# A change to a kernel

A Trainium2 kernel in Tile for eight cores. Each change is traced through the code before it is run; then its result is given, and at the end why.

## The inputs

From the reference program:

~~~python
kernel_name = 'mk_sandwich_d1_jaxref_r8_e15035'
~~~

The reference program's inputs, by name, type and shape, before any split over the cores:

~~~text
L0_attn_x: bfloat16 [4, 1024, 128]
L0_attn_wq: bfloat16 [1024, 128]
L0_attn_wk: bfloat16 [1024, 128]
L0_attn_wv: bfloat16 [1024, 128]
L0_attn_wo: bfloat16 [128, 1024]
L0_ffn_lin0_w: bfloat16 [128, 128]
L0_ffn_lin0_b: bfloat16 [128]
L0_ffn_swi1_w1: bfloat16 [128, 128]
L0_ffn_swi1_b1: bfloat16 [128]
L0_ffn_swi1_w2: bfloat16 [128, 128]
L0_ffn_swi1_b2: bfloat16 [128]
L0_ffn_gate_w: bfloat16 [8, 128]
L0_ffn_exp_w1: bfloat16 [8, 128, 128]
L0_ffn_exp_w3: bfloat16 [8, 128, 128]
L0_ffn_exp_w2: bfloat16 [8, 128, 128]
L0_ffn_sh_w1: bfloat16 [128, 256]
L0_ffn_sh_w3: bfloat16 [128, 256]
L0_ffn_sh_w2: bfloat16 [256, 128]
L0_ffn_lin1_w: bfloat16 [128, 128]
L0_ffn_lin1_b: bfloat16 [128]
L0_ffn_swi2_w1: bfloat16 [128, 128]
L0_ffn_swi2_b1: bfloat16 [128]
L0_ffn_swi2_w2: bfloat16 [128, 128]
L0_ffn_swi2_b2: bfloat16 [128]
~~~

## The kernel

This version passes the check below. Parts that the changes do not touch are left out, as marked.

~~~python
import numpy as np
import ml_dtypes
import concourse.bass as bass
from concourse import mybir
BF = mybir.dt.bfloat16
F32 = mybir.dt.float32
ALU = mybir.AluOpType
ACTF = mybir.ActivationFunctionType
GROUP = [list(range(8))]
PSUM = bass.MemoryType.PSUM
EPS = 1e-5
def input_shard_spec():
# ... lines 13 to 19 left out
def _tables():
    T, hd = 1024, 64
    inv = (1.0 / 10000.0 ** (np.arange(0, hd, 2, dtype=np.float32) / hd)).astype(np.float32)
    fr = np.outer(np.arange(T, dtype=np.float32), inv)
    cos = np.cos(fr).T.astype(np.float32)
    sin = np.sin(fr).T.astype(np.float32)
    cos = np.tile(cos, (4, 1)).astype(ml_dtypes.bfloat16)
    sin = np.tile(sin, (4, 1)).astype(ml_dtypes.bfloat16)
    ident = np.eye(128, dtype=np.float32)
    perm = np.zeros((128, 128), np.float32)
    for p in range(128):
# ... lines 31 to 37 stand in the diff
    "add": [1, 1] + [0] * 14,
    "vp": [0] * 8,
    "ot": [0] * 12,
# ... lines 41 to 46 stand in the diff
        self.pool, self.shape, self.dt, self.name = pool, shape, dt, name
        self.tag, self.bufs, self.real, self.avail = tag, bufs, real, avail
        self.writer = None
        self.readers = []
        self.pending = 0
        self.slotted = False
    def __getitem__(self, idx):
        if self.real is None:
# ... lines 55 to 59 left out
            self.real = self.pool.tile(list(self.shape), self.dt, name=self.name, **kw)
        return self.real[idx]
class Plan:
    GAP = {"PE": 190.0, "DVE": 150.0, "ACT": 200.0, "POOL": 120.0, "CC": 100.0}
# ... lines 64 to 74 stand in the diff
            if t.writer is not None:
                o["deps"].add(t.writer)
            o["deps"].update(t.readers)
        o["deps"].discard(o["n"])
        for t in o["r"]:
            t.readers.append(o["n"])
        for t in o["w"]:
            t.writer, t.readers = o["n"], []
        for t in set(o["r"] + o["w"]):
            t.pending += 1
        self.ops.append(o)
        return o["n"]
    def schedule(self):
        ops = self.ops
# ... lines 89 to 109 left out
        order = []
        mode = 0
        while len(order) < len(ops):
            best = None
            for e in engines:
                cand = []
                for o in ready[e]:
                    t = max(t_ready[o["n"]], free[e]) + (108.0 if e == "PE" and o["mode"] != mode else 0.0)
                    ok = True
                    for x in o["w"]:
                        if x.tag and not x.slotted and x.real is None:
                            heap = slots.setdefault(x.tag, [0.0] * x.bufs)
                            if not heap:
                                ok = False
                                break
                            t = max(t, min(heap))
# ... lines 126 to 132 stand in the diff
                        best = (key, o)
            assert best is not None, "no instruction can start"
            (t, _), o = best
            e = o["eng"]
            ready[e].remove(o)
            for x in o["w"]:
                if x.tag and not x.slotted and x.real is None:
                    x.slotted = True
                    slots[x.tag].remove(min(slots[x.tag]))
            o["start"], o["end"] = t, t + o["dur"]
            if e == "PE":
                mode = o["mode"]
            free[e] = o["end"]
            for x in set(o["r"] + o["w"]):
                x.pending -= 1
                x.last = max(getattr(x, "last", 0.0), o["end"] + self.GAP[e])
                if not x.pending and x.slotted:
                    slots[x.tag].append(x.last)
            order.append(o)
            for u in users[o["n"]]:
# ... lines 153 to 159 stand in the diff
    return 68 + 1.042 * n
def dv2(n):
    return 68 + 0.521 * n
def ac(n):
    return 52 + 0.833 * n
def kernel(tc, ins, outs):
# ... lines 166 to 172 left out
    consts_d = nc.inline_tensor(consts_np, "const_tab")
    plan = Plan()
    plan.rank = K["rank"][3]
    op = plan.op
    sb = tc.tile_pool(name="sb", bufs=1)
    wk_pool = tc.tile_pool(name="wk", bufs=2)
    ps = tc.tile_pool(name="ps", bufs=2, space=PSUM)
    with sb as sb, wk_pool as wk, ps as ps:
        def S_tile():
            return LTile(ps, [128, 2, 512], F32, "S", tag="S", bufs=2)
        def O_tile(shape=(128, 512), dt=F32):
            return LTile(ps, list(shape), dt, "O", tag="O", bufs=4)
        def SB(shape, dt, name):
            return LTile(sb, shape, dt, name)
        def WK(shape, dt, name, bufs, tag=None):
            return LTile(wk, shape, dt, name, tag=tag or name, bufs=bufs)
        def loaded(shape, dt, name, avail):
            t = sb.tile(list(shape), dt, name=name)
            return LTile(sb, shape, dt, name, real=t, avail=avail)
        x_h = [loaded([128, 4, 128], BF, f"x_h{h}", 2200 + 3300 * h) for h in range(2)]
        wraw = {nm: loaded([128, 4, 128], BF, nm + "_raw", av)
                for nm, av in (("wk", 2600), ("wq", 3900), ("wv", 5000))}
        def xload(h):
            nc.sync.dma_start(out=x_h[h][:],
                              in_=xin[0, 512 * h:512 * h + 512, :].rearrange("(p n) d -> p n d", n=4))
# ... lines 198 to 203 stand in the diff
        sinH = [loaded([128, 512], BF, f"sin{h}", 4400 + 2000 * h) for h in range(2)]
        xload(0)
        wload("wk", nc.scalar)
        nc.sync.dma_start(out=con1[:], in_=consts_d[:, 0:256])
        wload("wq", nc.sync)
        nc.sync.dma_start(out=sinH[0][:], in_=sin_d[:, 0:512])
        nc.sync.dma_start(out=cosH[0][:], in_=cos_d[:, 0:512])
        wload("wv", nc.sync)
# ... lines 212 to 217 stand in the diff
        nc.sync.dma_start(out=wo_raw[:], in_=ins["L0_attn_wo"][:, :])
        fw = {}
        for nm in ("lin0_w", "swi1_w1", "swi1_w2", "lin1_w", "swi2_w1", "swi2_w2"):
            w = sb.tile([128, 128], BF, name=nm)
            nc.sync.dma_start(out=w[:], in_=ins["L0_ffn_" + nm][:, :])
            fw[nm] = w
        for nm in ("exp_w1", "exp_w3", "exp_w2"):
            w = sb.tile([128, 8, 128], BF, name=nm)
            nc.sync.dma_start(out=w[:], in_=ins["L0_ffn_" + nm][:, :, :].rearrange("e d h -> d e h"))
            fw[nm] = w
        for nm in ("sh_w1", "sh_w3"):
            w = sb.tile([128, 256], BF, name=nm)
            nc.sync.dma_start(out=w[:], in_=ins["L0_ffn_" + nm][:, :])
            fw[nm] = w
# ... lines 232 to 237 left out
        for i, nm in enumerate(("lin0_b", "swi1_b1", "swi1_b2", "lin1_b")):
            nc.sync.dma_start(out=bias_bf[i:i + 1, :], in_=ins["L0_ffn_" + nm][:].rearrange("(o d) -> o d", o=1))
        biasB = sb.tile([128, 2, 128], BF, name="biasB")
        for i, nm in enumerate(("swi2_b1", "swi2_b2")):
            nc.sync.dma_start(out=biasB[:, i, :], in_=ins["L0_ffn_" + nm][:].partition_broadcast(128))
        inv128 = sb.tile([128, 128], BF, name="inv128")
        neghalf = sb.tile([128, 8], F32, name="neghalf")
        nc.gpsimd.memset(neghalf[:], -0.5)
        Vr = sb.tile([128, 8, 8, 65], BF, name="V")
        nc.gpsimd.memset(Vr[:, :, :, 64:65], 1.0)
        Vt = [LTile(None, None, None, None, real=Vr) for n in range(8)]
# ... lines 249 to 254 left out
        def transpose(o, i):
            nc.tensor.transpose(o, i, ident)
        xn = [[SB([128, 128], BF, f"xn{h}_{n}") for n in range(4)] for h in range(2)]
        xnT = [SB([128, 512], BF, f"xnT{h}") for h in range(2)]
        def ln_half(h):
            st = [SB([128, 6], F32, f"st{h}_{n}") for n in range(4)]
            mv = [SB([128, 2, 2], F32, f"mv{h}{g}") for g in range(2)]
            std = [SB([128, 2], F32, f"std{h}{g}") for g in range(2)]
            rstd = [SB([128, 2], F32, f"rstd{h}{g}") for g in range(2)]
            for g in range(2):
                for n in (2 * g, 2 * g + 1):
                    op("DVE", 202, [x_h[h]], [st[n]], lambda n=n: nc.vector.bn_stats(st[n][:], x_h[h][:, n, :]))
                def aggr(g=g):
                    for n in range(2):
                        nc.vector.bn_aggr(mv[g][:, n, :], st[2 * g + n][:])
                op("DVE", 150, st[2 * g:2 * g + 2], [mv[g]], aggr)
                op("POOL", 178, [mv[g]], [std[g]], lambda g=g: nc.gpsimd.tensor_scalar(
                    std[g][:], mv[g][:, :, 1], EPS, None, ALU.add))
# ... lines 273 to 281 stand in the diff
            op("DVE", 598, [tp], [xnT[h]], lambda: nc.vector.tensor_copy(
                xnT[h][:].rearrange("c (p n) -> c n p", n=4), tp[:]))
        wT = {}
        def wprep(nm):
            for kind in (("R", "T") if nm != "wv" else ("T",)):
                t = SB([128, 512], BF, nm + kind)
                tp = O_tile([128, 4, 128], F32 if kind == "R" else BF)
                def mm(tp=tp, kind=kind):
                    for j in range(4):
                        if kind == "R":
                            nc.tensor.matmul(tp[:, j, :], wraw[nm][:, j, :], perm, start=True, stop=True)
                        else:
                            transpose(tp[:, j, :], wraw[nm][:, j, :])
                op("PE", 320, [wraw[nm], con1], [tp], mm)
                op("ACT", 478, [tp], [t], lambda t=t, tp=tp: nc.scalar.copy(
                    t[:].rearrange("c (p n) -> c n p", n=4), tp[:]))
# ... lines 298 to 304 stand in the diff
            t1 = WK([128, 512], BF, "t1", 3)
            t2 = WK([128, 512], BF, "t2", 3)
            cs, sn, xt = cosH[h], sinH[h], xnT[h]
            wr, wt = wT[nm + "R"], wT[nm + "T"]
            op("PE", 263, [wr, xt], [b], lambda: nc.tensor.matmul(
                b[:], wr[:, 128 * p:128 * p + 128], xt[:], start=True, stop=True))
            op("PE", 263, [wt, xt], [a], lambda: nc.tensor.matmul(
                a[:], wt[:, 128 * p:128 * p + 128], xt[:], start=True, stop=True))
            if act_b:
# ... lines 314 to 320 stand in the diff
            if add_eng == "DVE":
                op("DVE", 335, [t1, t2], [d], lambda: nc.vector.tensor_tensor(d[:], t1[:], t2[:], ALU.add))
            else:
                op("POOL", 1105, [t1, t2], [d], lambda: nc.gpsimd.tensor_tensor(d[:], t1[:], t2[:], ALU.add))
        def vproj(n):
            a = O_tile()
            xt = xnT[n // 4]
            o = 128 * (n % 4)
            op("PE", 263, [xt, wT["wvT"]], [a], lambda: nc.tensor.matmul(
                a[:], xt[:, o:o + 128], wT["wvT"][:], start=True, stop=True))
            if K["vp"][n]:
                op("DVE", 602, [a], [Vt[n]], lambda: nc.vector.tensor_copy(
                    Vr[:, n, :, 0:64], a[:].rearrange("p (h d) -> p h d", h=8)))
            else:
                op("ACT", 478, [a], [Vt[n]], lambda: nc.scalar.copy(
                    Vr[:, n, :, 0:64], a[:].rearrange("p (h d) -> p h d", h=8)))
        CH = [(0, 512), (512, 256), (768, 256)]
        rl_all = sb.tile([128, 64], F32, name="rl_all")
        woT = SB([128, 4, 128], BF, "woT")
        Pt = {}
        def score_groups(q0, w):
            blocks = [(kb, q0, w) for kb in range(q0 // 128)]
            blocks += [(q0 // 128 + j, q0 + 128 * j, w - 128 * j) for j in range(w // 128)]
            groups = []
            for kb, qs, n in blocks:
                for g in groups:
                    used = g[-1][0] + g[-1][3]
                    if used + n <= 512:
                        g.append((used, kb, qs, n))
                        break
                else:
                    groups.append([(0, kb, qs, n)])
            return groups
        def scores(c, p):
            cq0, cw = CH[c]
            for gi, g in enumerate(score_groups(cq0, cw)):
                s = S_tile()
                pt = WK([128, 2, 512], BF, "P", 3, tag=f"P{gi}")
# ... lines 359 to 365 stand in the diff
                        for h in range(2):
                            nc.tensor.matmul(
# ... lines 368 to 379 stand in the diff
                    Pt[c, p, kb] = (pt, o, qs)
        OT = {}
        rl_at = [0]
        def pv(c, p):
            cq0, cw = CH[c]
            nq = cw // 128
# ... lines 386 to 407 stand in the diff
                op("DVE", 90, [o], [rl], lambda o=o, rv=rv: nc.vector.reciprocal(rv, o[:, :, :, 64]))
                op("DVE", 335, [o, rl], [osb], lambda o=o, rv=rv, i0=i0: nc.vector.tensor_tensor(
                    osb[:, i0:i0 + 2, :, :], o[:, :, :, 0:64],
                    rv.unsqueeze(3).broadcast_to([128, 2, 2, 64]), ALU.mult))
            tp = O_tile([128, 512], BF)
# ... lines 413 to 415 left out
            op("PE", 70 * nq, [osb], [tp], tr)
            ot = WK([128, 512], BF, "ot", 2, tag=f"ot{p}")
            if K["ot"][4 * c + p]:
                op("ACT", ac(cw), [tp], [ot], lambda: nc.scalar.copy(ot[:, 0:cw], tp[:, 0:cw]))
            else:
                op("DVE", dv2(cw), [tp], [ot], lambda: nc.vector.tensor_copy(ot[:, 0:cw], tp[:, 0:cw]))
            OT[c, p] = ot
        arecv = {}
        def wo_exchange(c):
            cq0, cw = CH[c]
            nt = cw // 8
            a = O_tile()
            ots = [OT[c, p] for p in range(4)]
            for p in range(4):
                op("PE", 0.52 * cw, [ots[p], woT], [a], lambda p=p: nc.tensor.matmul(
                    a[:, 0:cw], woT[:, p, :], ots[p][:, 0:cw], start=(p == 0), stop=(p == 3)))
            s = SB([128, 8, nt], BF, f"asend{c}")
            r = SB([128, 8, nt], BF, f"arecv{c}")
            op("DVE", dv(cw), [a], [s], lambda: nc.vector.tensor_copy(
                s[:], a[:, 0:cw].rearrange("p (t s) -> p s t", s=8)))
            def send():
                s[:], r[:]
                with tc.collective(replica_groups=GROUP, shared_outs=[r[:]], sems=1) as cc:
                    (recv,) = cc.sems
# ... lines 440 to 446 stand in the diff
            xr = SB([128, 8, 128], BF, "xr")
            def send():
                with tc.collective(replica_groups=GROUP, shared_outs=[xr[:]], sems=1) as cc:
                    (recv,) = cc.sems
                    inc = cc.remote_dma_broadcast_einops(
                        xr[:], x_2[:], remote_sem=recv, rearrange="R p S f -> S p R f")
                    cc.wait_inc(recv, inc, acquire=[xr[:]])
                xrv = xr[:].rearrange("p (j par two) d -> p j par two d", par=2, two=2)
                for par in range(2):
                    nc.sync.dma_start(out=xres[0][64 * par:64 * par + 64, :, :], in_=xrv[0:64, :, par, 0, :])
# ... lines 457 to 463 stand in the diff
        def ffn_prep():
            tp = O_tile([128, 512], BF)
            def tr():
                for pp in range(4):
                    transpose(tp[:, 128 * pp:128 * pp + 128], wo_raw[:, 128 * pp:128 * pp + 128])
            op("PE", 280, [wo_raw, con1], [tp], tr)
            op("DVE", 331, [tp], [woT], lambda: nc.vector.tensor_copy(woT[:].rearrange("p a b -> p (a b)"), tp[:]))
            tpb = O_tile([128, 512], BF)
            def tr2():
                nc.tensor.transpose(tpb[:, 0:8], gate_raw[:], ident[0:8, 0:8])
                nc.tensor.transpose(tpb[:, 8:12], bias_bf[:], ident[0:4, 0:4])
# ... lines 475 to 481 stand in the diff
            cq0, cw_ = CH[c]
            nj = cw_ // 256
            NT = 128 * nj
            nt = cw_ // 8
            nb = 4 // nj
            EPT = 512 // NT
# ... lines 488 to 513 stand in the diff
                    op("DVE", dv(W), [u, s], [dst], lambda: nc.vector.scalar_tensor_tensor(
                        dst[:], s[:], 0.5, u[:, 0:W], ALU.mult, ALU.mult))
            def stats(src, nm):
                s6 = F([128, nj, 6], F32, "s6" + nm)
                m2 = F([128, nj, 2], F32, "m2" + nm)
                rs = F([128, nj], F32, "rs" + nm)
                v = F([128, nj], F32, "v" + nm)
                def st():
                    for j in range(nj):
                        nc.vector.bn_stats(s6[:, j, :], src[:, 128 * j:128 * j + 128])
                def ag():
                    for j in range(nj):
                        nc.vector.bn_aggr(m2[:, j, :], s6[:, j, :])
                op("DVE", 202 * nj, [src], [s6], st)
                op("DVE", 75 * nj, [s6], [m2], ag)
                op("POOL", 175, [m2], [v], lambda: nc.gpsimd.tensor_scalar(v[:], m2[:, :, 1], EPS, None, ALU.add))
                op("POOL", 340 + 165 * nj, [v], [rs], lambda: nc.gpsimd.tensor_tensor(
                    rs[:], v[:], neghalf[:, 0:nj], ALU.pow))
                return m2, rs
# ... lines 533 to 540 left out
            op("PE", 70 * 2 * nb * nj, [r], [ap], gather, mode=2 + nj)
            m2, rs = stats(ap, "a")
            x1 = F([128, NT], F32, "x1")
            def resid():
                for j in range(nj):
                    sl = slice(128 * j, 128 * j + 128)
# ... lines 547 to 553 stand in the diff
                    sl = slice(128 * j, 128 * j + 128)
                    nc.vector.tensor_scalar(
                        xb[:, sl], x1[:, sl], m2b[:, j, 0:1], rsb[:, j:j + 1], ALU.subtract, ALU.mult)
            op("DVE", 140 * nj, [x1, m2b, rsb], [xb], norm)
            tp = O_tile([128, 512], BF)
            def tr():
                for j in range(nj):
                    transpose(tp[:, 128 * j:128 * j + 128], xb[:, 128 * j:128 * j + 128])
# ... lines 562 to 579 stand in the diff
                    nc.tensor.matmul(gl[:, j, :], h1[:, 128 * j:128 * j + 128], gateT[:], start=True, stop=True)
            op("PE", 60 * nj, [h1, gateT], [gl], gmm)
            cw = F([128, nj, 8], BF, "cw")
            top = F([128, nj, 8], F32, "top")
            hd = F([128, nj], F32, "hd")
# ... lines 585 to 588 left out
            op("DVE", 70, [top], [hd], lambda: nc.vector.tensor_scalar_mul(hd[:], top[:, :, 0], -0.5))
            th = F([128, nj, 8], F32, "th")
# ... lines 591 to 595 left out
            op("DVE", 73, [th], [den], lambda: nc.vector.tensor_scalar(den[:], th[:], -1.0, 1.0, ALU.mult, ALU.add))
# ... lines 597 to 599 left out
            op("DVE", 77, [th, rden], [ex], lambda: nc.vector.scalar_tensor_tensor(
                ex[:], th[:], 1.0, rden[:], ALU.add, ALU.mult))
            em = F([128, nj, 8], F32, "em")
            sm = F([128, nj], F32, "sm")
            def emask():
                for j in range(nj):
                    nc.vector.scalar_tensor_tensor(
                        em[:, j, :], gl[:, j, :], top[:, j, 3:4], ex[:, j, :], ALU.is_ge, ALU.mult,
                        accum_out=sm[:, j:j + 1])
# ... lines 609 to 611 left out
            op("DVE", 77, [em, rsm], [cw], lambda: nc.vector.tensor_tensor(
                cw[:], em[:], rsm[:].unsqueeze(2).broadcast_to([128, nj, 8]), ALU.mult))
            mms = []
            hus = []
            for it in range(8 // EPT + 1):
                shared = it == 0
                ne = min(EPT, 2) if shared else EPT
                W = ne * NT
                if hot:
                    S = S_tile()
                    g = u = S
                else:
                    g, u = O_tile(), O_tile()
                def gum(which, t, it=it, shared=shared, ne=ne):
                    wn = ("sh_w1", "sh_w3") if shared else ("exp_w1", "exp_w3")
                    for ee in range(ne):
                        e = EPT * (it - 1) + ee
                        w = fw[wn[which]][:, 128 * ee:128 * ee + 128] if shared else fw[wn[which]][:, e, :]
                        o = t[:, which, NT * ee:NT * ee + NT] if hot else t[:, NT * ee:NT * ee + NT]
                        nc.tensor.matmul(o, w, h1[:], start=True, stop=True)
                op("PE", ne * (10 + 0.52 * NT), [h1], [g], lambda g=g, f=gum: f(0, g))
                op("PE", ne * (10 + 0.52 * NT), [h1], [u], lambda u=u, f=gum: f(1, u))
                hu = F([128, W], BF, f"hu{it}")
                if hot:
                    s = F([128, W], BF, f"s{it}")
# ... lines 637 to 643 stand in the diff
            yT = O_tile([128, NT])
            nm = 8 + 2
            at = [0]
            def acc(w2, src, lo):
                first, last = at[0] == 0, at[0] == nm - 1
                at[0] += 1
                op("PE", 0.52 * NT + 5, [src], [yT], lambda: nc.tensor.matmul(
                    yT[:], w2, src[:, lo:lo + NT], start=first, stop=last))
            for ee in range(2):
                acc(fw["sh_w2"][:, ee, :], hus[0], NT * ee)
            for it in range(1, 8 // EPT + 1):
                cb = O_tile([128, EPT, NT])
                def cbm(cb=cb, it=it):
                    for ee in range(EPT):
                        e = EPT * (it - 1) + ee
                        for j in range(nj):
                            nc.tensor.matmul(
# ... lines 661 to 689 stand in the diff
            ob = F([128, NT], BF, "ob")
            yf = F([128, NT], F32, "yf")
            def fnorm():
                for j in range(nj):
                    sl = slice(128 * j, 128 * j + 128)
                    nc.vector.tensor_scalar(yf[:, sl], f[:, sl], m2c[:, j, 0:1], rsc[:, j:j + 1], ALU.subtract, ALU.mult)
            op("DVE", 140 * nj, [f, m2c, rsc], [yf], fnorm)
            op("DVE", 68 + 1.042 * NT, [yf, x1], [ob], lambda: nc.vector.tensor_tensor(ob[:], yf[:], x1[:], ALU.add))
            def finish():
                ogs = [sb.tile([128, 8, 128], BF, name=f"og{c}_{j}") for j in range(nj)]
                with tc.collective(replica_groups=GROUP, shared_outs=[o[:] for o in ogs], sems=1) as cc:
                    (recv,) = cc.sems
                    inc = 0
                    for j in range(nj):
                        inc += cc.remote_dma_broadcast_einops(
                            ogs[j][:], ob[:, 128 * j:128 * j + 128], remote_sem=recv, repeat="R p f -> S p R f")
                    cc.wait_inc(recv, inc, acquire=[o[:] for o in ogs])
                for j in range(nj):
                    for b in range(nb):
                        eng = nc.scalar if tail and b % 2 else nc.sync
                        eng.dma_start(
# ... lines 711 to 744 stand in the diff
                if pp == 3:
                    wo_exchange(pc)
                    if not K["silu"][pc]:
                        plan.rank = K["rank"][pc]
                        ffn(pc)
                        plan.rank = K["rank"][3]
        last = Pt[2, 3, 7][0]
        op("ACT", 1283 + 94, [last], [warm[1]], lambda: nc.scalar.activation(warm[1][:], last[:, 0, 0:1], ACTF.Silu))
        pv(*order[-1])
        wo_exchange(2)
        for c in range(3):
            if K["silu"][c]:
                plan.rank = K["rank"][c]
# ... lines 758 to 762 left out
~~~

## The check

Each version is built for the chip and then run in the instruction-level simulator with its race detector on. The run must end, and the outputs must be finite and agree with the reference within bounds. A version can fail by a data race, a semaphore race, a deadlock, NaN or inf, wrong values, a read of memory that it has not written, or a refusal by the build. The simulator fills memory that was never written with NaN and refuses most reads of bytes that still belong to an earlier tile. Tile gives a tile its slot at its first write; tiles of one tag take their slots in the order in which the code first writes them, while other ready work may be reordered; a deadlock over slots is found when the kernel is built.

## Change 1, to the kernel above

~~~diff
--- before.py
+++ after.py
@@ -31,7 +31,14 @@
         if p % 16 < 8:
             perm[p + 8, p] = -1.0
             perm[p, p + 8] = 1.0
-    consts = np.concatenate([ident, perm], axis=1).astype(ml_dtypes.bfloat16)
+    r = np.arange(64)[:, None]
+    m = np.arange(128)[None, :]
+    parts = []
+    for lo in (0, 64):
+        sel = (m == r + lo).astype(np.float32)
+        val = np.where(m < r + lo, -3.0e38, 0.0).astype(np.float32)
+        parts += [np.tile(sel, (2, 1)), np.tile(val, (2, 1))]
+    consts = np.concatenate([ident, perm] + parts, axis=1).astype(ml_dtypes.bfloat16)
     return cos, sin, consts
 K = {
     "ab": [1, 1] * 4 + [0, 0] * 4,
@@ -41,6 +48,13 @@
     "silu": [0, 1, 1],
     "rank": [3.0, 2.0, 0.0, 1.0],
     "tol": 100.0,
+    "mask": [0] * 12,
+    "look": [1] * 8,
+    "vpos": [0, 0, 0, 0, 3, 3, 3, 3],
+    "shift": {},
+    "hc": [0] * 6,
+    "t2": [0] * 16,
+    "lnp": [0],
 }
 class LTile:
     def __init__(self, pool, shape, dt, name, tag=None, bufs=None, real=None, avail=0.0):
@@ -64,11 +78,15 @@
     SELF = {"PE": 0.0, "DVE": 125.0, "ACT": 130.0, "POOL": 100.0, "CC": 0.0}
     def __init__(self):
         self.ops = []
+        self.kinds = set()
         self.rank = 0.0
-    def op(self, eng, dur, r, w, fn, lag=0.0, mode=0):
-        o = dict(eng=eng, dur=dur, mode=mode, fn=fn, r=list(r), w=list(w), deps=set(), n=len(self.ops),
-                 prio=(self.rank, len(self.ops)), lag=lag)
+    def op(self, eng, dur, r, w, fn, lag=0.0, mode=0, ahead=0.0, rank=None):
+        kind = eng + "." + fn.__qualname__.split("<locals>.", 1)[-1].replace("<locals>.", "")
+        self.kinds.add(kind)
+        o = dict(eng=eng, dur=dur, mode=mode, ahead=ahead, fn=fn, r=list(r), w=list(w), deps=set(), n=len(self.ops),
+                 prio=(self.rank if rank is None else rank, len(self.ops) + K["shift"].get(kind, 0)), lag=lag)
         for t in o["r"]:
+            assert t.writer is not None or t.real is not None, t.name
             if t.writer is not None:
                 o["deps"].add(t.writer)
         for t in o["w"]:
@@ -126,7 +144,7 @@
                     if ok:
                         cand.append((t, o["prio"], o))
                 for t, prio, o in cand:
-                    if any(p2[0] < prio[0] and t2 < t + o["dur"] - K["tol"] for t2, p2, _ in cand):
+                    if any(p2[0] == 0.0 < prio[0] and t2 < t + o["dur"] - K["tol"] for t2, p2, _ in cand):
                         continue
                     key = (t, prio)
                     if best is None or key < best[0]:
@@ -153,7 +171,7 @@
                 left[u] -= 1
                 if not left[u]:
                     arm(ops[u])
-        order.sort(key=lambda o: (o["start"], o["prio"]))
+        order.sort(key=lambda o: (o["start"] - o["ahead"], o["prio"]))
         self.makespan = max(o["end"] + o["lag"] for o in ops)
         return order
 def dv(n):
@@ -198,6 +216,7 @@
         def wload(nm, eng):
             eng.dma_start(out=wraw[nm][:], in_=ins["L0_attn_" + nm][:, :].rearrange("(p n) c -> p n c", n=4))
         con1 = loaded([128, 256], BF, "con1", 2900)
+        con2 = loaded([128, 512], BF, "con2", 7000)
         ident = con1[:, 0:128]
         perm = con1[:, 128:256]
         cosH = [loaded([128, 512], BF, f"cos{h}", 4800 + 2000 * h) for h in range(2)]
@@ -212,6 +231,7 @@
         xload(1)
         nc.sync.dma_start(out=cosH[1][:], in_=cos_d[:, 512:1024])
         nc.sync.dma_start(out=sinH[1][:], in_=sin_d[:, 512:1024])
+        nc.sync.dma_start(out=con2[:], in_=consts_d[:, 256:768])
         x_2 = loaded([128, 8, 128], BF, "x_2", 9000)
         nc.sync.dma_start(out=x_2[:], in_=xin[0, :, :].rearrange("(p n) d -> p n d", n=8))
         wo_raw = loaded([128, 512], BF, "wo_raw", 9000)
@@ -273,9 +293,12 @@
                 op("POOL", 664, [std[g]], [rstd[g]], lambda g=g: nc.gpsimd.tensor_tensor(
                     rstd[g][:], std[g][:], neghalf[:, 0:2], ALU.pow))
             for n in range(4):
-                op("DVE", 223, [x_h[h], mv[n // 2], rstd[n // 2]], [xn[h][n]], lambda n=n: nc.vector.tensor_scalar(
-                    xn[h][n][:], x_h[h][:, n, :], mv[n // 2][:, n % 2, 0:1], rstd[n // 2][:, n % 2:n % 2 + 1],
-                    ALU.subtract, ALU.mult))
+                on_pool = h == 1 and K["lnp"][0] and n % 2
+                eng = nc.gpsimd if on_pool else nc.vector
+                op("POOL" if on_pool else "DVE", 492 if on_pool else 223, [x_h[h], mv[n // 2], rstd[n // 2]], [xn[h][n]],
+                   lambda n=n, eng=eng: eng.tensor_scalar(
+                       xn[h][n][:], x_h[h][:, n, :], mv[n // 2][:, n % 2, 0:1], rstd[n // 2][:, n % 2:n % 2 + 1],
+                       ALU.subtract, ALU.mult))
             tp = O_tile([128, 4, 128], BF)
             for j in range(4):
                 op("PE", 70, [xn[h][j], con1], [tp], lambda j=j: transpose(tp[:, j, :], xn[h][j][:]))
@@ -298,7 +321,7 @@
                 wT[nm + kind] = t
         kT = [[SB([128, 512], BF, f"kT{p}_{h}") for h in range(2)] for p in range(4)]
         qT = [[SB([128, 512], BF, f"qT{p}_{h}") for h in range(2)] for p in range(4)]
-        def rope(dst, nm, p, h, add_eng, act_b):
+        def rope(dst, nm, p, h, add_eng, act_b, t2_pool):
             a = O_tile()
             b = O_tile()
             d = dst[p][h]
@@ -314,7 +337,10 @@
                 tb = WK([128, 512], BF, "tb", 3)
                 op("ACT", 478, [b], [tb], lambda: nc.scalar.copy(tb[:], b[:]))
                 op("DVE", 602, [a, cs], [t1], lambda: nc.vector.tensor_tensor(t1[:], a[:], cs[:], ALU.mult))
-                op("DVE", 335, [tb, sn], [t2], lambda: nc.vector.tensor_tensor(t2[:], tb[:], sn[:], ALU.mult))
+                if t2_pool:
+                    op("POOL", 1105, [tb, sn], [t2], lambda: nc.gpsimd.tensor_tensor(t2[:], tb[:], sn[:], ALU.mult))
+                else:
+                    op("DVE", 335, [tb, sn], [t2], lambda: nc.vector.tensor_tensor(t2[:], tb[:], sn[:], ALU.mult))
             else:
                 op("DVE", 602, [b, sn], [t2], lambda: nc.vector.tensor_tensor(t2[:], b[:], sn[:], ALU.mult))
                 op("DVE", 602, [a, cs], [t1], lambda: nc.vector.tensor_tensor(t1[:], a[:], cs[:], ALU.mult))
@@ -359,7 +385,8 @@
                 width = max(o + n for (o, _, _, n) in g)
                 q = qT[p][cq0 // 512]
                 ks = {kT[p][kb // 4] for (_, kb, _, _) in g}
-                cost = sum(20 + 0.513 * n for (_, kb, _, n) in g)
+                on_pe = K["mask"][4 * c + p]
+                cost = sum(20 + 0.513 * n + (100 if on_pe and kb * 128 >= cq0 else 0) for (_, kb, _, n) in g)
                 def mm(s=s, g=g, q=q):
                     for (o, kb, qs, n) in g:
                         kk = kT[p][kb // 4]
@@ -368,12 +395,21 @@
                                 s[:, h, o:o + n],
                                 kk[64 * h:64 * h + 64, 128 * (kb % 4):128 * (kb % 4) + 128],
                                 q[64 * h:64 * h + 64, qs % 512:qs % 512 + n],
-                                start=True, stop=True)
-                op("PE", cost, [q] + list(ks), [s], mm, mode=1)
+                                start=True, stop=not (on_pe and kb * 128 >= cq0))
+                        if on_pe and kb * 128 >= cq0:
+                            for j, wd in ((0, 64), (1, 128)):
+                                for h in range(2):
+                                    rows = slice(64 * h, 64 * h + 64)
+                                    nc.tensor.matmul(
+                                        s[:, h, o:o + wd],
+                                        con2[rows, 256 * j:128 + 256 * j],
+                                        con2[rows, 128 + 256 * j:128 + 256 * j + wd],
+                                        start=False, stop=(j == 1))
+                op("PE", cost, [q] + ([con2] if on_pe else []) + list(ks), [s], mm, mode=1)
                 op("ACT", ac(2 * width), [s], [pt], lambda s=s, pt=pt, width=width: nc.scalar.activation(
                     pt[:, :, 0:width], s[:, :, 0:width], ACTF.Exp, scale=0.125))
                 for (o, kb, qs, n) in g:
-                    if kb * 128 >= cq0:
+                    if kb * 128 >= cq0 and not on_pe:
                         op("POOL", 351, [pt], [pt], lambda pt=pt, o=o: nc.gpsimd.affine_select(
                             pt[:, :, o:o + 128], pt[:, :, o:o + 128], [[0, 2], [1, 128]], ALU.is_ge, 0.0,
                             base=0, channel_multiplier=-1))
@@ -386,22 +422,32 @@
             osb = WK([128, 4, 2, 64], BF, "osb", 3)
             for i0 in range(0, nq, 2):
                 o = O_tile([128, 2, 2, 65])
-                need, cnt = [], 0
+                tiles = []
                 for i in range(i0, i0 + 2):
-                    nk = cq0 // 128 + i + 1
-                    cnt += nk
-                    need += [Pt[c, p, kb][0] for kb in range(nk)] + [Vt[kb] for kb in range(nk)]
-                def mm(o=o, i0=i0):
+                    for kb in range(cq0 // 128 + i + 1):
+                        if Pt[c, p, kb][0] not in tiles:
+                            tiles.append(Pt[c, p, kb][0])
+                parts = [tiles[:-1], tiles[-1:]] if p == 3 and len(tiles) > 1 else [tiles]
+                done = set()
+                for part in parts:
+                    blocks = []
                     for h in range(2):
                         for i in range(i0, i0 + 2):
                             nk = cq0 // 128 + i + 1
-                            for kb in range(nk):
-                                pt, off, qs = Pt[c, p, kb]
-                                col = off + cq0 + 128 * i - qs
-                                nc.tensor.matmul(
-                                    o[:, i - i0, h, :], pt[:, h, col:col + 128], Vr[:, kb, 2 * p + h, :],
-                                    start=(kb == 0), stop=(kb == nk - 1))
-                op("PE", 34 * 2 * cnt, list(set(need)), [o], mm)
+                            mine = [kb for kb in range(nk) if Pt[c, p, kb][0] in part]
+                            for kb in mine:
+                                blocks.append((h, i, kb, not done, False))
+                                done.add((h, i))
+                    if part[-1] is tiles[-1]:
+                        blocks[-1] = blocks[-1][:4] + (True,)
+                    def mm(o=o, i0=i0, blocks=blocks):
+                        for h, i, kb, first, last in blocks:
+                            pt, off, qs = Pt[c, p, kb]
+                            col = off + cq0 + 128 * i - qs
+                            nc.tensor.matmul(
+                                o[:, i - i0, h, :], pt[:, h, col:col + 128], Vr[:, kb, 2 * p + h, :],
+                                start=first, stop=last)
+                    op("PE", 34 * len(blocks), list(part) + [Vt[kb] for kb in sorted({b[2] for b in blocks})], [o], mm)
                 rl = SB([128, 1], F32, "rl_dep")
                 rv = rl_all[:, rl_at[0]:rl_at[0] + 4].rearrange("p (i h) -> p i h", i=2)
                 rl_at[0] += 4
@@ -440,7 +486,7 @@
                     inc = cc.remote_dma_broadcast_einops(
                         r[:], s[:], remote_sem=recv, rearrange="R p S f -> S p R f")
                     cc.wait_inc(recv, inc, acquire=[r[:]])
-            op("CC", 100, [s], [r], send, lag=2400 + 2.5 * cw)
+            op("POOL", 500, [s], [r], send, lag=1900 + 2.5 * cw, ahead=900)
             arecv[c] = r
         xres = [SB([128, 2, 128], BF, "xresA"), SB([128, 1, 128], BF, "xresB"), SB([128, 1, 128], BF, "xresC")]
         def x_exchange():
@@ -457,7 +503,19 @@
                 for ci, p0 in ((1, 64), (2, 96)):
                     for b in range(4):
                         nc.sync.dma_start(out=xres[ci][32 * b:32 * b + 32, 0, :], in_=xr[p0:p0 + 32, 2 * b, :])
-            op("CC", 100, [x_2], xres, send, lag=12000)
+            op("POOL", 1200, [x_2], xres, send, lag=12000)
+        xstat = {}
+        def x_stats(c):
+            s6 = SB([128, 6], F32, f"xs6{c}")
+            m2 = SB([128, 1, 2], F32, f"xm2{c}")
+            vxe = SB([128, 1], F32, f"vxe{c}")
+            op("DVE", 202, [xres[c]], [s6], lambda: nc.vector.bn_stats(s6[:], xres[c][:, 0, :]))
+            op("DVE", 75, [s6], [m2], lambda: nc.vector.bn_aggr(m2[:, 0, :], s6[:]))
+            op("DVE", 70, [m2], [vxe], lambda: nc.vector.tensor_scalar_add(vxe[:], m2[:, 0, 1:2], EPS))
+            xstat[c] = (m2, vxe)
+        fold = {nm: SB([128, 128], BF, nm + "F") for nm in ("swi1_w1", "swi1_w2", "swi2_w1", "swi2_w2")}
+        biasF = SB([128, 2], F32, "biasF")
+        biasC = SB([128, 4], BF, "biasC")
         gateT = SB([128, 8], BF, "gateT")
         biasT = SB([128, 4], F32, "biasT")
         bhalf = SB([128, 1], F32, "bhalf")
@@ -475,7 +533,30 @@
             op("PE", 100, [gate_raw, bias_bf, con1], [tpb], tr2)
             op("DVE", 70, [tpb], [gateT], lambda: nc.vector.tensor_copy(gateT[:], tpb[:, 0:8]))
             op("DVE", 70, [tpb], [biasT], lambda: nc.vector.tensor_copy(biasT[:], tpb[:, 8:12]))
-            op("DVE", 70, [biasT], [bhalf], lambda: nc.vector.tensor_scalar_mul(bhalf[:], biasT[:, 1:2], 0.5))
+            op("DVE", 70, [tpb], [biasC], lambda: nc.vector.tensor_copy(biasC[:], tpb[:, 8:12]))
+            tl = O_tile([128, 2, 128], BF)
+            def tr3():
+                transpose(tl[:, 0, :], fw["lin0_w"][:])
+                transpose(tl[:, 1, :], fw["lin1_w"][:])
+            op("PE", 140, [con1, wo_raw], [tl], tr3)
+            linT = SB([128, 2, 128], BF, "linT")
+            op("ACT", 265, [tl], [linT], lambda: nc.scalar.copy(linT[:], tl[:]))
+            tf = O_tile([128, 512])
+            def prod():
+                for i, nm in enumerate(fold):
+                    nc.tensor.matmul(tf[:, 128 * i:128 * i + 128], linT[:, i // 2, :], fw[nm][:], start=True, stop=True)
+            op("PE", 270, [linT], [tf], prod)
+            for i, nm in enumerate(fold):
+                op("ACT", 159, [tf], [fold[nm]], lambda i=i, nm=nm: nc.scalar.copy(
+                    fold[nm][:], tf[:, 128 * i:128 * i + 128]))
+            tb2 = O_tile([128, 2])
+            def bprod():
+                for i, nm in enumerate(("swi1_w1", "swi1_w2")):
+                    nc.tensor.matmul(tb2[:, i:i + 1], fw[nm][:], biasC[:, 0:1], start=True, stop=True)
+            op("PE", 70, [biasC], [tb2], bprod)
+            op("DVE", 70, [tb2, biasT], [biasF], lambda: nc.vector.tensor_tensor(
+                biasF[:], tb2[:], biasT[:, 1:3], ALU.add))
+            op("DVE", 70, [biasF], [bhalf], lambda: nc.vector.tensor_scalar_mul(bhalf[:], biasF[:, 0:1], 0.5))
         def ffn(c):
             tail = c == 2
             hot = K["silu"][c]
@@ -488,26 +569,26 @@
             r = arecv[c]
             def F(shape, dt, name):
                 return SB(shape, dt, f"{name}_{c}")
-            def silu_mul(dst, W, nm, g, u, bg=None, bu=None):
+            def silu_mul(dst, W, nm, g, u, biased=False, rank=None):
                 s = F([128, W], BF, "s" + nm)
-                gd = [g] + ([biasT, bhalf] if bg else [])
+                gd = [g] + ([biasF, bhalf] if biased else [])
                 if hot:
                     op("ACT", ac(W), gd + [warm[1]], [s], lambda: nc.scalar.activation(
-                        s[:], g[:, 0:W], ACTF.Silu, **(dict(bias=bg[0]) if bg else {})))
+                        s[:], g[:, 0:W], ACTF.Silu, **(dict(bias=biasF[:, 0:1]) if biased else {})))
                 else:
                     t = F([128, W], BF, "t" + nm)
                     op("ACT", ac(W), gd, [t], lambda: nc.scalar.activation(
-                        t[:], g[:, 0:W], ACTF.Tanh, scale=0.5, **(dict(bias=bg[1]) if bg else {})))
+                        t[:], g[:, 0:W], ACTF.Tanh, scale=0.5, **(dict(bias=bhalf[:, 0:1]) if biased else {})))
                     gb = g
-                    if bg:
+                    if biased:
                         gb = F([128, W], F32, "gb" + nm)
                         op("DVE", dv(W), gd, [gb], lambda: nc.vector.tensor_scalar(
-                            gb[:], g[:, 0:W], bg[0], 0.5, ALU.add, ALU.mult))
+                            gb[:], g[:, 0:W], biasF[:, 0:1], 0.5, ALU.add, ALU.mult))
                     op("DVE", dv(W), [t, gb], [s], lambda: nc.vector.scalar_tensor_tensor(
                         s[:], t[:], 1.0, gb[:, 0:W], ALU.add, ALU.mult))
-                if bu is not None:
-                    op("DVE", dv(W), [u, s, biasT], [dst], lambda: nc.vector.scalar_tensor_tensor(
-                        dst[:], u[:, 0:W], bu, s[:], ALU.add, ALU.mult))
+                if biased:
+                    op("DVE", dv(W), [u, s, biasF], [dst], lambda: nc.vector.scalar_tensor_tensor(
+                        dst[:], u[:, 0:W], biasF[:, 1:2], s[:], ALU.add, ALU.mult))
                 elif hot:
                     op("DVE", dv(W), [u, s], [dst], lambda: nc.vector.tensor_tensor(dst[:], s[:], u[:, 0:W], ALU.mult))
                 else:
@@ -547,7 +628,23 @@
                     nc.vector.scalar_tensor_tensor(
                         x1[:, sl], ap[:, sl], rs[:, j:j + 1], xres[c][:, j, :], ALU.mult, ALU.add)
             op("DVE", 202 * nj, [ap, rs, xres[c]], [x1], resid)
-            m2b, rsb = stats(x1, "b")
+            if nj > 1:
+                m2b, rsb = stats(x1, "b")
+            else:
+                m2b, vxe = xstat[c]
+                cov = F([128, 1], F32, "cov")
+                junk = F([128, NT], F32, "junk")
+                w1 = F([128, 1], F32, "w1")
+                w2_ = F([128, 1], F32, "w2_")
+                rsb = F([128, 1], F32, "rsb")
+                op("DVE", 202, [ap, xres[c]], [cov, junk], lambda: nc.vector.scalar_tensor_tensor(
+                    junk[:], ap[:], 2.0 / 128.0, xres[c][:, 0, :], ALU.mult, ALU.mult, accum_out=cov[:]))
+                op("POOL", 175, [m2, rs, cov], [w1], lambda: nc.gpsimd.tensor_scalar(
+                    w1[:], m2[:, 0, 1:2], rs[:, 0:1], cov[:, 0:1], ALU.mult, ALU.add))
+                op("POOL", 175, [w1, rs, vxe], [w2_], lambda: nc.gpsimd.tensor_scalar(
+                    w2_[:], w1[:], rs[:, 0:1], vxe[:, 0:1], ALU.mult, ALU.add))
+                op("POOL", 505, [w2_], [rsb], lambda: nc.gpsimd.tensor_tensor(
+                    rsb[:], w2_[:], neghalf[:, 0:1], ALU.pow))
             xb = F([128, NT], BF, "xb")
             def norm():
                 for j in range(nj):
@@ -562,18 +659,13 @@
             op("PE", 70 * nj, [xb], [tp], tr)
             hT = F([128, NT], BF, "hT")
             op("DVE", dv2(NT), [tp], [hT], lambda: nc.vector.tensor_copy(hT[:], tp[:, 0:NT]))
-            a = O_tile()
-            op("PE", 0.52 * NT, [hT], [a], lambda: nc.tensor.matmul(
-                a[:, 0:NT], fw["lin0_w"][:], hT[:], start=True, stop=True))
-            h0 = F([128, NT], BF, "h0")
-            op("DVE", dv(NT), [a, biasT], [h0], lambda: nc.vector.tensor_scalar_add(h0[:], a[:, 0:NT], biasT[:, 0:1]))
             g1, u1 = O_tile(), O_tile()
-            op("PE", 0.52 * NT, [h0], [g1], lambda: nc.tensor.matmul(
-                g1[:, 0:NT], fw["swi1_w1"][:], h0[:], start=True, stop=True))
-            op("PE", 0.52 * NT, [h0], [u1], lambda: nc.tensor.matmul(
-                u1[:, 0:NT], fw["swi1_w2"][:], h0[:], start=True, stop=True))
+            op("PE", 0.52 * NT, [hT, fold["swi1_w1"]], [g1], lambda: nc.tensor.matmul(
+                g1[:, 0:NT], fold["swi1_w1"][:], hT[:], start=True, stop=True))
+            op("PE", 0.52 * NT, [hT, fold["swi1_w2"]], [u1], lambda: nc.tensor.matmul(
+                u1[:, 0:NT], fold["swi1_w2"][:], hT[:], start=True, stop=True))
             h1 = F([128, NT], BF, "h1")
-            silu_mul(h1, NT, "a", g1, u1, bg=(biasT[:, 1:2], bhalf[:, 0:1]), bu=biasT[:, 2:3])
+            silu_mul(h1, NT, "a", g1, u1, biased=True)
             gl = O_tile([128, nj, 8])
             def gmm():
                 for j in range(nj):
@@ -637,7 +729,7 @@
                     op("ACT", ac(W), [S, warm[1]], [s], lambda s=s, S=S, W=W: nc.scalar.activation(
                         s[:], S[:, 0, 0:W], ACTF.Silu))
                     op("DVE", dv(W), [S, s], [hu], lambda s=s, S=S, W=W, hu=hu: nc.vector.tensor_tensor(
-                        hu[:], s[:], S[:, 1, 0:W], ALU.mult))
+                        hu[:], s[:], S[:, 1, 0:W], ALU.mult), rank=plan.rank + (0.25 if tail else 0.0))
                 else:
                     silu_mul(hu, W, f"e{it}", g, u)
                 hus.append(hu)
@@ -661,29 +753,31 @@
                                 cb[:, ee, 128 * j:128 * j + 128], cw[:, j, e:e + 1].broadcast_to([128, 128]), ident,
                                 start=True, stop=True)
                 op("PE", 290, [cw], [cb], cbm)
-                cbs = F([128, 512], BF, f"cbs{it}")
-                op("ACT", 478, [cb], [cbs], lambda cb=cb, cbs=cbs: nc.scalar.copy(
-                    cbs[:], cb[:].rearrange("p a b -> p (a b)")))
                 hc = F([128, 512], BF, f"hc{it}")
-                op("DVE", 335, [hus[it], cbs], [hc], lambda it=it, cbs=cbs, hc=hc: nc.vector.tensor_tensor(
-                    hc[:], hus[it][:], cbs[:], ALU.mult))
+                if K["hc"][(0, 4, 6)[c] + it - 1 if c < 2 else 0] and c < 2 or c == 2 and it == 1:
+                    op("DVE", 602, [hus[it], cb], [hc], lambda it=it, cb=cb, hc=hc: nc.vector.tensor_tensor(
+                        hc[:], hus[it][:], cb[:].rearrange("p a b -> p (a b)"), ALU.mult))
+                else:
+                    cbs = F([128, 512], BF, f"cbs{it}")
+                    op("ACT", 478, [cb], [cbs], lambda cb=cb, cbs=cbs: nc.scalar.copy(
+                        cbs[:], cb[:].rearrange("p a b -> p (a b)")))
+                    op("DVE", 335, [hus[it], cbs], [hc], lambda it=it, cbs=cbs, hc=hc: nc.vector.tensor_tensor(
+                        hc[:], hus[it][:], cbs[:], ALU.mult))
                 for ee in range(EPT):
                     acc(fw["exp_w2"][:, EPT * (it - 1) + ee, :], hc, NT * ee)
             h2 = F([128, NT], BF, "h2")
             op("DVE", dv(NT), [yT], [h2], lambda: nc.vector.tensor_copy(h2[:], yT[:]))
-            a2 = O_tile()
-            op("PE", 0.52 * NT, [h2], [a2], lambda: nc.tensor.matmul(
-                a2[:, 0:NT], fw["lin1_w"][:], h2[:], start=True, stop=True))
-            h3 = F([128, NT], BF, "h3")
-            op("DVE", dv(NT), [a2, biasT], [h3], lambda: nc.vector.tensor_scalar_add(h3[:], a2[:, 0:NT], biasT[:, 3:4]))
             g2, u2 = O_tile(), O_tile()
             for t, k in ((g2, 0), (u2, 1)):
                 def bmm(t=t, k=k):
                     for j in range(nj):
                         sl = slice(128 * j, 128 * j + 128)
                         nc.tensor.matmul(t[:, sl], inv128[:], biasB[:, k, :], start=True, stop=False)
-                        nc.tensor.matmul(t[:, sl], h3[:, sl], fw[("swi2_w1", "swi2_w2")[k]][:], start=False, stop=True)
-                op("PE", 140 * nj, [h3], [t], bmm)
+                        nm = ("swi2_w1", "swi2_w2")[k]
+                        nc.tensor.matmul(
+                            t[:, sl], biasC[:, 3:4].broadcast_to([128, 128]), fw[nm][:], start=False, stop=False)
+                        nc.tensor.matmul(t[:, sl], h2[:, sl], fold[nm][:], start=False, stop=True)
+                op("PE", 210 * nj, [h2, biasC, fold["swi2_w1"], fold["swi2_w2"]], [t], bmm)
             f = F([128, NT], F32, "f")
             silu_mul(f, NT, "f", g2, u2)
             m2c, rsc = stats(f, "c")
@@ -711,34 +805,44 @@
                             out=out[nb * j + b, cq0:cq0 + cw_, :].rearrange("(t s) d -> t (s d)", s=8),
                             in_=ogs[j][nt * b:nt * b + nt, :, :].rearrange("p s d -> p (s d)"))
             done = SB([128, 1], F32, "done")
-            op("CC", 100, [ob], [done], finish, lag=3000 + 3000)
+            op("POOL", 500, [ob], [done], finish, lag=5500 + 700 * nj, ahead=900)
         ET = mybir.EngineType
         op("ACT", 1283 + 94, [], [warm[0]], lambda: nc.scalar.activation(warm[0][:], epst[:], ACTF.Exp))
         order = [(c, p) for c in range(3) for p in range(4)]
         def ropes(k):
             c2, p2 = order[k]
             for i, (dst, nm) in enumerate(((kT, "wk"), (qT, "wq"))):
-                rope(dst, nm, p2, c2, ("POOL", "DVE")[K["add"][2 * k + i]], K["ab"][2 * k + i])
+                rope(dst, nm, p2, c2, ("POOL", "DVE")[K["add"][2 * k + i]], K["ab"][2 * k + i], K["t2"][2 * k + i])
+        plan.rank = 0.0
         ln_half(0)
         wprep("wk")
         wprep("wq")
         ropes(0)
+        recorded = {0}
+        def ropes_upto(k):
+            for i in range(k + 1):
+                if i < 8 and i not in recorded:
+                    recorded.add(i)
+                    ropes(i)
         for k, (c, p) in enumerate(order):
             scores(c, p)
+            plan.rank = K["rank"][3]
             if k == 0:
                 wprep("wv")
-                ropes(1)
-                for n in range(4):
-                    vproj(n)
-                x_exchange()
             if k == 1:
                 ln_half(1)
-            if 2 <= k + 1 < 8:
-                ropes(k + 1)
+            if k < 8:
+                ropes_upto(k + max(1, K["look"][k]) if k > 1 else max(k + 1, min(3, k + K["look"][k])))
+            for n in range(8):
+                if K["vpos"][n] == k:
+                    vproj(n)
+            if k == 0:
+                x_exchange()
             if k == 3:
-                for n in range(4, 8):
-                    vproj(n)
                 ffn_prep()
+            if k == 5:
+                x_stats(1)
+                x_stats(2)
             if k >= 1:
                 pc, pp = order[k - 1]
                 pv(pc, pp)
~~~

### Trace

1. The diff, in order.
 - `consts` widens to 768 columns.
 - `K` gains `mask`, `look`, `vpos`, `shift`, `hc`, `t2` and `lnp`, mostly zeros.
 - `op` gains `ahead` and `rank`, a `kind` string, and an assert that a read tile has a writer or is real.
 - `schedule` changes its preference test. Its sort key becomes `o["start"] - o["ahead"]`.
 - `con2` [128,512] is added and loaded.
 - `ln_half` and `rope` gain optional Pool variants.
 - `scores` gains an optional mask on TensorE.
 - `pv` splits its matmuls into parts and sets start and stop once per O bank.
 - `wo_exchange` and `finish` move from "CC" to "POOL", with `ahead=900`. `x_exchange` moves without `ahead`.
 - `x_stats`, `fold`, `biasF` and `biasC` are new. lin0 and lin1 are folded into the swi weights.
 - `ffn` for one-column chunks derives its second variance from `xstat`. `hc` may read PSUM `cb` directly.
 - The main loop records ropes and vproj through `look` and `vpos`.

2. Constants. `ident` and `perm` give 256 columns, and four 128-wide parts give 768 in all. The load `consts_d[:, 256:768]` is 512 wide, the width of `con2`. Each `np.tile(..., (2, 1))` makes 64 rows into 128. `mask` is all zero, so `con2` is loaded and never read. `stop=not (on_pe and ...)` is then True, as before.

3. The assert on readers: which read could lack a writer when recorded?
 - At k=0 `ropes_upto(max(1, min(3, 1)))` records ropes(1); at k=1 index 2; at k=2 index 3; at k=3 index 4, which needs `xnT[1]` from `ln_half(1)` at k=1. At k=7 the index reaches 8 and `i < 8` stops it.
 - vproj 0..3 run at k=0 after `wprep("wv")`, and 4..7 at k=3.
 - `ffn(0)` is recorded at k=4, after `ffn_prep` at k=3. `ffn(1)` and `ffn(2)` come after `x_stats` at k=5 and after `warm[1]` is written.
 No read fails the assert at recording time.

4. `pv` flags. For c=0 the groups are P0={kb0}, P1={kb1,kb3}, P2={kb2}. With i0=0 the tiles are [P0,P1]. For p=3 the parts are [P0] and [P1].
 - Part one: (0,0,0) has start True, because `done` is empty; (0,1,0), (1,0,0) and (1,1,0) have start False. Part two: (0,1,1), then (1,1,1) with stop True.
 - Could later groups accumulate onto old PSUM? The tile is 2*2*65*4 = 1040 bytes, in one bank, and all 128 partitions are written. The Trainium skill (PSUM) says the first flagged matmul clears the bits over the whole bank for the quadrants it writes, and later disjoint columns overwrite where the bit is clear. The groups use disjoint columns, so this is the permitted idiom.
 - The second part writes `o`, so it depends on the first through `t.writer`.

5. Folded weights. `linT` is the transpose of lin0, so `matmul(tf, linT, fw)` gives lin0 @ w1, and `g1` is its transpose times `hT`. The bias becomes w1.T b0 + b1 in `biasF`, and `bhalf` is half of its first column. In `bmm` the `biasC[:, 3:4]` broadcast as stationary operand gives b3 @ w in each row, added with start False after a start True on the same columns. For j=1 the new start clears bits only after j=0 has ended. The algebra and the flags agree.

6. Variance. The target is rs²·var(ap) + 2·rs·E[ap·x] + var(x) + eps. `w1 = var*rs + cov` and `w2_ = w1*rs + vxe` give that when ap has zero mean. `resid` already multiplies `ap` by `rs` without subtracting a mean; the centring lines are left out. The Pool operands here are SBUF tiles, and DVE takes one PSUM input. `hc` on DVE likewise has one PSUM input, `cb`. Its index reaches (0,4)[c]+it-1 = 5 at most, inside a list of 6.

7. `ahead`. Where is the emitted order fixed? `order.sort(key=lambda o: (o["start"] - o["ahead"], o["prio"]))` is the last ordering in `schedule`, and the function returns that list. The calling loop is left out, but the list gives the order in which the functions are meant to run, and Tile derives dependencies from the order of traced accesses. An op sorted ahead of its producer would therefore read a tile before any write of it is traced.

8. Does 900 exceed the distance to a producer? Take the c=2 `finish`.
 - Its input `ob` is written by DVE in 68 + 1.042*128 = 201. With DVE's GAP of 150, and if Pool is free, `finish` starts 351 after that add starts. Its key is 351 − 900 = −549 relative to the add.
 - The add's own key is 0, since its `ahead` defaults to 0.0. `finish` is therefore listed before the write of `ob`, and before `fnorm` too, which starts about 140 + 125 earlier.
 - Could a busy Pool push `finish` more than 549 later? At the tail the last Pool work in that chain, the `pow` in `stats`, ends before `fnorm` starts, and nothing later in the chain uses Pool.

9. The other users. For c=1 and c=2 in `wo_exchange`, the copy to `s` lasts 68 + 1.042*256 = 335, so `send` is ready at 485 and its key is −415. For c=0 the copy lasts 601.5, ready at 751.5, key −148.5. All three sends precede their copies when Pool is free at that time. The line `s[:], r[:]` creates the tiles but writes nothing. The `deps` set still holds the producer, but it governs only `start`; nothing after the sort restores that order. The dependency lists are not passed to Tile in any printed line.

10. Consequence. `remote_dma_broadcast_einops(r[:], s[:], ...)` is traced while `s` has no write. Tile has no earlier writer to wait on; the later copy becomes a write after a read. The `s` and `ob` tiles each have their own name in a pool with bufs=1, so no earlier contents under that name could stand in. The source bytes are thus unwritten. Previously the same ops sorted at their plain start, at or after the producer's end, so the order held.

11. Weighing. Steps 2 to 6 close. Step 8 is near certain for `finish` at the tail, since Pool is free there, and step 9 makes the exchanges likely as well. The forecast is a collective source read before anything has written it, met first at an `asend` tile or otherwise at `ob`. NaN would be the downstream form, but the unwritten read comes first.

Verdict before the run: it reads memory that it has not written, or goes out of bounds (chance of passing: 8 in 100).

### Result

The version read memory that it had not written, or went out of bounds.

~~~text
concourse.bass_interp.WorkerFailure: Worker process crashed during simulation: 1 (exit code 1), 2 (exit code 1), 3 (exit code 1), 4 (exit code 1), 5 (exit code 1), 6 (exit code 1), 7 (exit code 1)
Worker 1 raised RuntimeError: Attempt to read data for sbuf tensor asend1_1098 (id: 212) accessed memory that's uninitialized
(The other workers' errors are in this exception's `raised`, and on stderr.)
~~~

## Trying a fix

Steps 7 to 10 found it: worker 1's `asend1_1098` is step 9's source tile `s` for c=1, read by a `send` sorted before its copy. This repair is to keep `ahead` while letting no operation sort before any entry of its `deps`; doing this at the sort covers every `send` and `finish`.

~~~diff
--- before.py
+++ after.py
@@ -172,5 +172,7 @@
                 if not left[u]:
                     arm(ops[u])
-        order.sort(key=lambda o: (o["start"] - o["ahead"], o["prio"]))
+        for o in order:
+            o["key"] = max([(o["start"] - o["ahead"], o["prio"])] + [ops[d]["key"] for d in o["deps"]])
+        order.sort(key=lambda o: o["key"])
         self.makespan = max(o["end"] + o["lag"] for o in ops)
         return order
~~~

Each operation is appended after its dependencies, so their keys exist when its own is computed. A key never falls below theirs, and the stable sort leaves a producer first on a tie. Operations without `ahead` keep their old keys, so PSUM slot order is untouched, and no new tile is added. The remaining risk is a fault that the early read hid: the folded weights, the derived variance, which rests on `ap` having zero mean, or the split `pv` groups. Chance of passing: 86 in 100.

The patched version passed the check.

The pass confirms that holding the order at the sort is enough and that no fault which the early read hid fails the check; the patched version was not run on a chip. The patch cures the fault. It gives up only that part of the lead which would place a `send` or `finish` before its producer, and takes back no part of the change. No run tested `finish` alone.

## Why change 1 failed

The deciding rule comes from the code and from Tile's tracking: dependencies follow the order in which accesses are issued, and `deps` shape only `start`. Before the change the sort key was the start itself, which `deps` had already placed after each producer.

A chip would be harmed too: by the code, each core would push old SBUF bytes to its peers, and the later copy would not reach them.

The trace in hindsight. Steps 7 and 9 decided the case, and both hold. The sums recount: 335 + 150 − 900 = −415 for c=1, 201 + 150 − 900 = −549 for `ob`, 751.5 − 900 = −148.5 for c=0. Applying the DVE gap to readiness rests on left-out lines of `schedule`, and issuing the ops in the returned order rests on the left-out caller. The message supports the issue order for c=1; it does not show the gap, but without the gap the key would only be lower. Step 6's zero mean of `ap` rests on left-out lines as well; the patched version's pass shows values within bounds on the test's inputs. Whether `asend2` or `ob` would also have been read early is not shown by the message. That each operation enters `order` after its `deps`, and no earlier than their starts, also rests on left-out lines of `schedule`; the fix relies on it for its claim that operations without `ahead` keep their old keys.

To carry over. When a hand scheduler's final sort key gains a lead time, subtract that lead from the op's start and compare the result with the sort key of each producer, which is its start less its own lead: dependencies that only set the start do not hold the order afterwards.
